# A change to a kernel

A Trainium2 kernel in raw Bass for eight cores. Each change is traced through the code before it is run; then its result is given, and at the end why.

## The inputs

From the reference program:

~~~python
kernel_name = 'mk_recurrent_d1_jaxref_2048_8c30a0'
def setup_inputs(seed: int = 0):
    np.random.seed(seed)
    _w = jnp.asarray
    def _L0_attn_setup():
        import jax, jax.numpy as jnp
        import numpy as np
        B, S, H, D = (2, 4096, 16, 128)
        HID = H * D
        C = 128
        EPS = 1e-06
        key = jax.random.key(seed)
        ks = jax.random.split(key, 9)
        sc = 0.02
        w = lambda k: jax.random.normal(k, (HID, HID), jnp.float32) * sc
        return {'x': jax.random.normal(ks[0], (B, S, HID), jnp.float32), 'Wq': w(ks[1]), 'bq': jnp.zeros((HID,), jnp.float32), 'Wk': w(ks[2]), 'bk': jnp.zeros((HID,), jnp.float32), 'Wv': w(ks[3]), 'bv': jnp.zeros((HID,), jnp.float32), 'Wo': w(ks[4]), 'bo': jnp.zeros((HID,), jnp.float32)}
    _L0_attn_in = _L0_attn_setup()
    def _L0_ffn_setup():
        import jax, jax.numpy as jnp
        import numpy as np
        EPS = 1e-05
        key = jax.random.key(seed)
        k1, k2 = jax.random.split(key)
        B, S, D_IN, D_OUT = (8, 2048, 2048, 2048)
        x = jax.random.normal(k1, (B, S, D_IN), dtype=jnp.float32)
        W = jax.random.normal(k2, (D_IN, D_OUT), dtype=jnp.float32)
        ln_w = jnp.ones((D_IN,), dtype=jnp.float32)
        ln_b = jnp.zeros((D_IN,), dtype=jnp.float32)
        return {'x': x, 'W': W, 'ln_w': ln_w, 'ln_b': ln_b}
    _L0_ffn_in = _L0_ffn_setup()
    _d = {
        "L0_attn_x": _L0_attn_in["x"],
        "L0_attn_Wq": _L0_attn_in["Wq"],
        "L0_attn_bq": _L0_attn_in["bq"],
        "L0_attn_Wk": _L0_attn_in["Wk"],
        "L0_attn_bk": _L0_attn_in["bk"],
        "L0_attn_Wv": _L0_attn_in["Wv"],
        "L0_attn_bv": _L0_attn_in["bv"],
        "L0_attn_Wo": _L0_attn_in["Wo"],
        "L0_attn_bo": _L0_attn_in["bo"],
        "L0_ffn_W": _L0_ffn_in["W"],
        "L0_ffn_ln_w": _L0_ffn_in["ln_w"],
        "L0_ffn_ln_b": _L0_ffn_in["ln_b"],
    }
    _x0 = _d["L0_attn_x"]
    _d["L0_attn_x"] = jax.random.normal(jax.random.fold_in(jax.random.key(seed), 1), (8, 4096, 2048), dtype=_x0.dtype)
    del _x0
    return _d
~~~

## The kernel

This version passes the check below. Parts that the changes do not touch are left out, as marked.

~~~python
import numpy as np
import ml_dtypes
from contextlib import ExitStack
import concourse.bass as bass
import concourse.mybir as mybir
from concourse.bass_utils import run_bass_kernel_spmd
F32 = mybir.dt.float32
BF16 = mybir.dt.bfloat16
AF = mybir.ActivationFunctionType
ALU = mybir.AluOpType
AX = mybir.AxisListType.X
S = 4096
D = 2048
H = 16
T = 1024
NP = S // T
NT = D // 128
MT = T // 128
EPS_LN = 1e-5
EPS_AT = 1e-6
N_CORES = 8
NG = 160
QK0 = 32
# ... lines 24 to 37 stand in the diff
        turn.append(("g", g))
# ... lines 39 to 46 stand in the diff
TURN = turn_of_banks()
PLACE = {what: k for k, what in enumerate(TURN)}
def unit(p, h, s):
    return (p * H + h) * 2 + s
def slot_units(t):
    hh, r = divmod(t, 4)
# ... lines 53 to 61 left out
def build_nc():
    nc = bass.Bass("TRN2", target_bir_lowering=False, dynamic_dma_scratch_size=8192)
    x_in = nc.dram_tensor("x", [S, D], F32, kind="ExternalInput")
# ... lines 65 to 74 left out
    lnb_in = nc.dram_tensor("lnb", [128, NT], F32, kind="ExternalInput")
    identb_in = nc.dram_tensor("identb", [128, 128], BF16, kind="ExternalInput")
    maskb_in = nc.dram_tensor("maskb", [128, 128], BF16, kind="ExternalInput")
    wscf = nc.dram_tensor("wscf", [4, 128, 8192], BF16, kind="Internal")
    with ExitStack() as ctx:
        e_ = ctx.enter_context
        def sb(name, shape, dt, cx=None):
            return (cx or ctx).enter_context(nc.sbuf_tensor(name, shape, dt))
        ring = [sb(f"ring{i}", [128, 8192], BF16) for i in range(3)]
        state = sb("state", [128, D], F32)
        c_b = sb("c_b", [128, D], F32)
        sg = [sb(f"sg{i}", [128, 512], BF16) for i in range(8)]
        brow = [sb(f"brow{i}", [128, 512], F32) for i in range(2)]
        xy = [sb(f"xy{i}", [128, 512], F32) for i in range(4)]
        identb = sb("identb_s", [128, 128], BF16)
        maskb = sb("maskb_s", [128, 128], BF16)
        ones_b = sb("ones_b", [128, 128], BF16)
        ones_f = sb("ones_f", [128, 128], F32)
        bq = sb("bq", [128, NT], F32)
# ... lines 94 to 101 stand in the diff
        lst = [sb(f"lst{i}", [128, 4], F32) for i in range(2)]
        r2 = sb("r2", [128, 2 * MT], F32)
        eps_ln = sb("eps_ln", [128, 1], F32)
# ... lines 105 to 111 left out
        with ExitStack() as cx:
            tf = [sb(f"tf{i}", [128, 512], F32, cx) for i in range(2)]
            to = [sb(f"to{i}", [128, 512], F32, cx) for i in range(2)]
            with ExitStack() as cy:
                qh = [sb(f"qh{i}", [128, T], BF16, cy) for i in range(2)]
                kh = [sb(f"kh{i}", [128, T], BF16, cy) for i in range(2)]
# ... lines 118 to 124 left out
            with ExitStack() as cy:
                xln = [sb(f"xln{i}", [128, D], F32, cy) for i in range(2)]
                xn = [sb(f"xn{i}", [128, D], BF16, cy) for i in range(2)]
                big = [sb(f"big{i}", [128, NT * T], BF16, cy) for i in range(2)]
                with ExitStack() as cz:
                    stg = [sb(f"stg{i}", [128, D], F32, cz) for i in range(2)]
                    tern = [sb(f"tern{i}", [128, D], BF16, cz) for i in range(4)]
# ... lines 132 to 148 stand in the diff
        s_br = [sem(f"br{i}") for i in range(2)]
        s_stg = [sem(f"stg{i}") for i in range(2)]
# ... lines 151 to 157 stand in the diff
        s_kv = sem("kv")
        s_z = sem("z")
        s_out = sem("out")
        s_aseq = sem("aseq")
        s_evq = sem("evq")
# ... lines 163 to 175 stand in the diff
        s_vev = sem("vev")
        s_fev = sem("fev")
        s_oev = sem("oev")
        s_yd = sem("yd")
# ... lines 180 to 186 left out
        s_nrm = sem("nrm")
        s_bn = sem("bn")
        s_xn = sem("xn")
# ... lines 190 to 196 stand in the diff
            return big[(2 * p + 1) % 3]
        def blocks(ap):
            return ap.rearrange("p (j c) -> p j c", c=128)
# ... lines 200 to 213 stand in the diff
                        "p (i t) -> p i t", t=T)[:, :, m * 128:(m + 1) * 128],
                    in_=xn[g % 2][:, :]).then_inc(s_xt[g % 2], 16)
            def load_bias(p, e):
                k = p * 8 + e
                if 2 <= e < 6:
                    sync.wait_ge(s_vev, p * 32 + (e - 1) * 8)
                elif e >= 6:
                    sync.wait_ge(s_oev, p * 32 + (e - 5) * 8)
                elif p > 0:
                    sync.wait_ge(s_oev, (p - 1) * 32 + (e + 3) * 8)
                src = (bv_in, bo_in)[e // 4]
                n = e % 4
                sync.dma_start(
                    out=brow[k % 2][:, :],
                    in_=src[0:1, n * 512:(n + 1) * 512].broadcast_to([128, 512])
                    ).then_inc(s_br[k % 2], 16)
            def load_piece(a, second):
                n, q = divmod(a, 4)
                k = a + 16 * second
                if second:
                    if a < 2:
# ... lines 235 to 242 stand in the diff
            def store_piece(b):
                n, q = divmod(b, 4)
                sync.wait_ge(s_wp, b + 1)
                sync.dma_start(out=wscf[n, :, q * D:(q + 1) * D],
                               in_=wpr[b % 2][:, 0:D]).then_inc(s_wst[b % 2], 16)
            def load_xr(p, n, m):
# ... lines 249 to 315 stand in the diff
                p, ci = divmod(c, NCHUNK)
                sl = c % 3
                if c >= 3:
                    gpsimd.wait_ge(s_mm, 8 * (c - 2))
                if ci < 4:
                    src = wv_in[ci, :, :]
                elif ci < 12:
                    src = wqk_in[ci - 4, :, :]
                elif ci % 2 == 0:
                    n = (ci - 12) // 2
                    src = wscf[n, :, :]
                    if p == 0:
                        gpsimd.wait_ge(s_wst[0], 16 * (2 * n + 2))
                        gpsimd.wait_ge(s_wst[1], 16 * (2 * n + 2))
                else:
                    src = wo_in[(ci - 12) // 2, :, :]
# ... lines 332 to 335 left out
            def store_y(k):
                pn, m = divmod(k, 8)
                p, n = divmod(pn, 4)
                g = p * MT + m
                gpsimd.wait_ge(s_yd, k + 1)
# ... lines 341 to 357 stand in the diff
        @block.scalar
        def _(scalar):
            chain = 0
            def chained(i):
                nonlocal chain
                chain += 1
                i.then_inc(s_aseq, 1)
                scalar.wait_ge(s_aseq, chain)
            def ln_rs(g):
                i = g % 2
                p, m = divmod(g, MT)
                r2c = (p % 2) * MT + m
                scalar.wait_ge(s_bn, g + 1)
                chained(scalar.activation(lst[i][:, 0:1], mv[i][:, 1:2], AF.Ln,
                                          bias=eps_ln[:, :]))
                scalar.activation(lst[i][:, 1:2], lst[i][:, 0:1], AF.Exp, scale=-0.5)
                chained(scalar.activation(lst[i][:, 2:3], lst[i][:, 0:1], AF.Exp,
                                          scale=-1.0))
                chained(scalar.activation(lst[i][:, 3:4], mv[i][:, 1:2], AF.Ln,
                                          bias=eps_ln[:, :], scale=lst[i][:, 2:3]))
                scalar.activation(r2[:, r2c:r2c + 1], lst[i][:, 3:4], AF.Exp,
                                  scale=-0.5).then_inc(s_r, 1)
            def evict_qk(p, t):
                h, r = divmod(t, 4)
                j = p * 64 + t
                b = (bq, bk)[r // 2]
                scalar.wait_ge(s_mm, p * NG + QK0 + t + 1)
                bank = pj[PLACE["g", p * NG + QK0 + t] % 4]
                if j >= 2:
                    scalar.wait_ge(s_kq, j - 1)
                if p > 0 and t < 2:
                    scalar.wait_ge(s_yd, p * 32)
                scalar.activation(ee[j % 2][:, :], bank[:, :], AF.Exp,
                                  bias=b[:, h:h + 1])
                scalar.activation(er[j % 2][:, :], bank[:, :], AF.Relu,
                                  bias=b[:, h:h + 1]).then_inc(s_evq, 1)
            def recip_z(u):
                scalar.wait_ge(s_z, u + 1)
                if u > 0:
                    scalar.wait_ge(s_nrm, u)
# ... lines 398 to 402 left out
            def state_first(u, h):
                if u % 2 == 1:
                    scalar.wait_ge(s_st, u)
                elif u >= 32:
# ... lines 407 to 409 left out
                scalar.copy(kvb[u % 2][:, 0:128], state[:, h * 128:(h + 1) * 128]
                            ).then_inc(s_s0, 1)
            def state_rest(u):
                scalar.wait_ge(s_ch, u + 1)
                scalar.copy(kvb[u % 2][:, 128:512], ch[:, :]).then_inc(s_s13, 1)
            def attention(p, t):
                z, a, kv = slot_units(t)
                if z:
                    recip_z(unit(p, *z))
                if a:
# ... lines 420 to 425 stand in the diff
                                  accum_out=wstat[:, a:a + 1]).then_inc(s_abs, 1)
            def weigh_piece(b):
                q = b % 4
                scalar.wait_ge(s_ter, b + 1)
                for i in range(4):
                    k = q * 4 + i
                    last = scalar.activation(
                        wpr[b % 2][:, i * 512:(i + 1) * 512],
# ... lines 434 to 485 stand in the diff
            def chained(i):
                nonlocal chain
                chain += 1
                i.then_inc(s_vseq, 1)
# ... lines 490 to 507 stand in the diff
                k = p * 8 + n
                vector.wait_ge(s_mm, p * NG + n * 8 + m + 1)
                if m == 0:
                    vector.wait_ge(s_br[k % 2], 16 * (k // 2 + 1))
                c0 = m * D + n * 512
                vector.tensor_tensor(vbuf(p)[:, c0:c0 + 512],
                                     pj[PLACE["g", p * NG + n * 8 + m] % 4][:, :],
                                     brow[k % 2][:, :], ALU.add).then_inc(s_vev, 1)
            def finish_qk(p, t):
                h, r = divmod(t, 4)
# ... lines 518 to 526 left out
                vector.scalar_tensor_tensor(
                    dst[:, s * 512:(s + 1) * 512], ee[j % 2][:, :], 1.0,
                    er[j % 2][:, :], ALU.min, ALU.add).then_inc(s_kq, 1)
# ... lines 530 to 535 left out
            def mask(u):
# ... lines 537 to 539 left out
                vector.tensor_tensor(
                    blocks(am[u % 2][:, :]), blocks(pa[:, :]),
                    maskb[:, :].unsqueeze(1).broadcast_to([128, 4, 128]),
                    ALU.mult).then_inc(s_am, 1)
            def sum_k(u, p, h, s):
# ... lines 545 to 548 left out
                vector.tensor_tensor_scan(cum[:, :], k, k, kc[:, h:h + 1],
                                          ALU.add, ALU.bypass).then_inc(s_scan, 1)
# ... lines 551 to 558 left out
            def states(u, h):
# ... lines 560 to 568 left out
                vector.tensor_tensor(ch[:, 256:384], ch[:, 128:256], kv[:, 256:384],
                                     ALU.add).then_inc(s_ch, 1)
# ... lines 571 to 574 left out
            def normalise(u, p, h, s):
                vector.wait_ge(s_out, u + 1)
                vector.wait_ge(s_rz, u + 1)
                vector.tensor_tensor(
                    bass.AP(vbuf(p), s * 4 * D + h * 128,
                            [[NT * T, 128], [D, 4], [1, 128]]),
                    blocks(po[:, :]), blocks(rz[:, :]), ALU.mult).then_inc(s_nrm, 1)
            def attention(p, t):
                z, a, kv = slot_units(t)
                if a:
                    u = unit(p, *a)
                    k_tokens(u)
                    mask(u)
                    sum_k(u, p, *a)
                if z:
                    normalise(unit(p, *z), p, *z)
                if kv:
                    u = unit(p, *kv)
                    states(u, kv[0])
                    q_sum_k(u, *kv)
# ... lines 595 to 597 left out
            def threshold_out():
                tot = pj[PLACE["scale", 0] % 4]
                vector.wait_ge(s_scl, 1)
                vector.tensor_scalar(thr[:, 0:1], tot[:, 0:1], 0.5 / (D * D), None,
                                     ALU.mult)
                vector.tensor_scalar(thr[:, 1:2], tot[:, 0:1], -0.5 / (D * D), None,
                                     ALU.mult).then_inc(s_thr, 1)
            def ternary(b):
                n, q = divmod(b, 4)
                k = 16 + b
# ... lines 608 to 614 stand in the diff
                vector.scalar_tensor_tensor(
                    tern[q][:, :], stg[k % 2][:, :], thr[:, 0:1], tern[q][:, :],
                    ALU.is_gt, ALU.subtract).then_inc(s_ter, 1)
            def evict_f(p, n, m):
                j = (p * 4 + n) * 8 + m
                i = FO0 + n * 16 + m
                vector.wait_ge(s_mm, p * NG + i + 1)
                if j >= 2:
                    vector.wait_ge(s_silu, j - 1)
                if p == 0 and m == 0:
                    vector.wait_ge(s_cb, n + 1)
                r2c = (p % 2) * MT + m
                vector.scalar_tensor_tensor(
                    tf[j % 2][:, :], pj[PLACE["g", p * NG + i] % 4][:, :], r2[:, r2c:r2c + 1],
                    c_b[:, n * 512:(n + 1) * 512], ALU.mult, ALU.add
                    ).then_inc(s_fev, 1)
            def evict_o(p, n, m):
# ... lines 632 to 634 left out
                vector.wait_ge(s_mm, p * NG + i + 1)
                if m == 0:
                    vector.wait_ge(s_br[k % 2], 16 * (k // 2 + 1))
                if j >= 2:
                    vector.wait_ge(s_yd, j - 1)
                vector.tensor_tensor(to[j % 2][:, :],
                                     pj[PLACE["g", p * NG + i] % 4][:, :],
                                     brow[k % 2][:, :], ALU.add).then_inc(s_oev, 1)
                vector.wait_ge(s_oev, j + 1)
                vector.wait_ge(s_silu, j + 1)
                chained(vector.tensor_tensor(to[j % 2][:, :], to[j % 2][:, :],
                                             sg[m][:, :], ALU.mult))
                vector.wait_ge(s_xr[j % 4], 16 * (j // 4 + 1))
                vector.tensor_tensor(xy[j % 4][:, :], to[j % 2][:, :], xy[j % 4][:, :],
                                     ALU.add).then_inc(s_yd, 1)
            vector.memset(eps_ln[:, :], EPS_LN)
            vector.memset(eps_at[:, :], EPS_AT)
            vector.memset(ones_b[:, :], 1.0)
# ... lines 653 to 684 stand in the diff
                        if t == SCALE_SLOT:
# ... lines 686 to 704 stand in the diff
                k = PLACE[what]
                if k >= 4:
# ... lines 707 to 714 stand in the diff
                        p, i = divmod(n, NG)
                        if i < QK0:
                            tensor.wait_ge(s_vev, p * 32 + i + 1)
                        elif i < FO0:
                            tensor.wait_ge(s_evq, p * 64 + i - QK0 + 1)
                        elif (i - FO0) % 16 < 8:
                            tensor.wait_ge(
                                s_fev, p * 32 + (i - FO0) // 16 * 8 + i % 8 + 1)
                        else:
                            tensor.wait_ge(
                                s_oev, p * 32 + (i - FO0) // 16 * 8 + i % 8 + 1)
                return pj[k % 4]
            def wait_chunk(c, j):
                tensor.wait_ge(s_w[c % 3][j], 16 * (c // 3 + 1))
            def rows(p, i, c, src, m):
                bank = take_bank(("g", p * NG + i))
                for k in range(NT):
                    if i % 8 == 0 and k % 4 == 0:
                        wait_chunk(c, k // 4)
                    last = tensor.matmul(
                        bank[:, :], src(k, m), ring[c % 3][:, k * 512:(k + 1) * 512],
                        start=(k == 0), stop=(k == NT - 1))
                last.then_inc(s_mm, 1)
            def columns(p, h, r, c):
                bank = take_bank(("g", p * NG + QK0 + h * 4 + r))
# ... lines 740 to 742 left out
                for k in range(NT):
                    if h % 2 == 0 and r % 2 == 0 and k % 8 == 0:
                        wait_chunk(c, r + k // 8)
                    last = tensor.matmul(
# ... lines 747 to 750 left out
                last.then_inc(s_mm, 1)
            def scores(u, p, h, s):
# ... lines 753 to 756 left out
                for j in range(4):
                    c0 = s * 512 + j * 128
                    last = tensor.transpose(pxt[u % 2][:, j * 128:(j + 1) * 128],
                                            k[:, c0:c0 + 128], identb[:, :])
                last.then_inc(s_kt, 1)
                if u > 0:
                    tensor.wait_ge(s_am, u)
                for j in range(4):
                    c0 = s * 512 + j * 128
                    last = tensor.matmul(pa[:, j * 128:(j + 1) * 128],
                                         k[:, c0:c0 + 128], q[:, c0:c0 + 128],
                                         start=True, stop=True)
                last.then_inc(s_a, 1)
            def outer(u, p, h, s):
                tensor.wait_ge(s_kft, u + 1)
                for j in range(4):
                    v0 = (s * 4 + j) * D + h * 128
                    last = tensor.matmul(px[u % 2][:, j * 128:(j + 1) * 128],
# ... lines 775 to 777 left out
                last.then_inc(s_kv, 1)
            def outputs(u, p, h, s):
# ... lines 780 to 787 left out
                if u > 0:
                    tensor.wait_ge(s_nrm, u)
                for j in range(4):
                    c0 = s * 512 + j * 128
                    v0 = (s * 4 + j) * D + h * 128
                    tensor.matmul(po[:, j * 128:(j + 1) * 128],
                                  kvb[u % 2][:, j * 128:(j + 1) * 128],
                                  q[:, c0:c0 + 128], start=True, stop=False)
                    last = tensor.matmul(po[:, j * 128:(j + 1) * 128],
# ... lines 797 to 799 left out
                last.then_inc(s_out, 1)
            def attention(p, t):
                z, a, kv = slot_units(t)
                if z:
                    outputs(unit(p, *z), p, *z)
                if a:
                    scores(unit(p, *a), p, *a)
                if kv:
                    outer(unit(p, *kv), p, *kv)
            def ternary(t):
                if t == SCALE_SLOT:
                    bank = take_bank(("scale", 0))
# ... lines 812 to 835 stand in the diff
                    return xbuf(p)[:, c0:c0 + 128]
# ... lines 837 to 866 stand in the diff
    if "nc" not in _NC_CACHE:
        _NC_CACHE["nc"] = build_nc()
    return _NC_CACHE["nc"]
def kernel(L0_attn_x, L0_attn_Wq, L0_attn_bq, L0_attn_Wk, L0_attn_bk,
# ... lines 871 to 874 left out
    def colmajor16(v):
        return np.ascontiguousarray(
            np.asarray(v, dtype=np.float32).reshape(NT, 128).T)
    def tiles(w, width):
        w = np.asarray(w, dtype=np.float32).reshape(NT, 128, D // width, width)
        return np.ascontiguousarray(w.transpose(2, 1, 0, 3)).reshape(
            D // width, 128, NT * width)
# ... lines 882 to 906 left out
~~~

## The check

Each version is built for the chip and then run in the instruction-level simulator with its race detector on. The run must end, and the outputs must be finite and agree with the reference within bounds. A version can fail by a data race, a semaphore race, a deadlock, NaN or inf, wrong values, a read of memory that it has not written, or a refusal by the build. The simulator fills memory that was never written with NaN and refuses most reads of bytes that still belong to an earlier tile.

## Change 1, to the kernel above

~~~diff
--- before.py
+++ after.py
@@ -24,14 +24,23 @@
 FO0 = 96
 NCHUNK = 20
 LAST_SLOT = 68
-SCALE_SLOT = 15
+SCALE_SLOT = 20
 def tern_slot(b):
-    return 17 + (11 * b) // 4
-def c_slot(n):
-    return tern_slot(4 * n + 3) + 2
+    return 22 + (19 * b) // 4
 TERN_AT = {tern_slot(b): b for b in range(16)}
-C_AT = {c_slot(n): n for n in range(4)}
-B_AT = {c_slot(n) + 1: n for n in range(4)}
+B_AT = {tern_slot(4 * n + 3) + 3: n for n in range(4)}
+def abs_step(a):
+    return 17 + 2 * a if a < 7 else QK0 + 2 * (a - 7) + 1
+ABS_AT = {abs_step(a): a for a in range(16)}
+def ln_step(p, m):
+    if p == 0:
+        return FO0 + 16 * (2 + m // 4) + 2 + 4 * (m % 4)
+    return FO0 + 16 * (m // 2) + 8 + 4 * (m % 2)
+LN_AT = [{ln_step(p, m): (p + 1) * MT + m for m in range(MT)} if p + 1 < NP else {}
+         for p in range(NP)]
+def of_fo(i):
+    n, m = divmod(i - FO0, 16)
+    return n, m % 8, m >= 8
 def turn_of_banks():
     turn = []
     for g in range(NP * NG):
@@ -39,8 +48,6 @@
         t = g - QK0
         if t == SCALE_SLOT:
             turn.append(("scale", 0))
-        if t in C_AT:
-            turn.append(("c", C_AT[t]))
         if t in B_AT:
             turn.append(("b", B_AT[t]))
     return turn
@@ -94,8 +101,6 @@
         bk = sb("bk", [128, NT], F32)
         lnw = sb("lnw_s", [128, NT], F32)
         lnb = sb("lnb_s", [128, NT], F32)
-        lnb3 = sb("lnb3", [128, 3 * NT], BF16)
-        lnr = sb("lnr", [128, 2 * NT], F32)
         kc = sb("kc", [128, H], F32)
         bst = [sb(f"bst{i}", [128, 24], F32) for i in range(2)]
         mv = [sb(f"mv{i}", [128, 2], F32) for i in range(2)]
@@ -132,17 +137,19 @@
                 with ExitStack() as cz:
                     wpr = [sb(f"wpr{i}", [128, 2 * D], BF16, cz) for i in range(2)]
                 big.append(sb("big2", [128, NT * T], BF16, cy))
-        c3 = xy[0]
+                xfirst = xln + stg
         pj = [e_(nc.psum_tensor(f"pj{i}", [128, 512], F32)) for i in range(4)]
         px = [e_(nc.psum_tensor(f"px{i}", [128, 512], F32)) for i in range(2)]
-        pxt = [t.ap().bitcast(BF16) for t in px]
         pa = e_(nc.psum_tensor("pa", [128, 512], F32))
         po = e_(nc.psum_tensor("po", [128, 512], F32))
+        pxt = [t.ap().bitcast(BF16) for t in px]
+        ptr = pxt + [t.ap().bitcast(BF16) for t in (pa, po)]
         def sem(name):
             return e_(nc.semaphore(name))
+        s_id = sem("id")
         s_ini = sem("ini")
         s_w = [[sem(f"w{i}_{j}") for j in range(4)] for i in range(3)]
-        s_x = [sem(f"x{i}") for i in range(2)]
+        s_x = [sem(f"x{i}") for i in range(4)]
         s_xt = [sem(f"xt{i}") for i in range(2)]
         s_xr = [sem(f"xr{i}") for i in range(4)]
         s_ys = [sem(f"ys{i}") for i in range(4)]
@@ -151,7 +158,7 @@
         s_wst = [sem(f"wst{i}") for i in range(2)]
         s_mm = sem("mm")
         s_scl = sem("scl")
-        s_cmm = sem("cmm")
+        s_tr = sem("tr")
         s_bmm = sem("bmm")
         s_kt = sem("kt")
         s_a = sem("a")
@@ -163,13 +170,15 @@
         s_silu = sem("silu")
         s_abs = sem("abs")
         s_wp = sem("wp")
-        s_c3 = sem("c3")
+        s_xc = sem("xc")
         s_cb = sem("cb")
         s_lnz = sem("lnz")
         s_rz = sem("rz")
         s_s0 = sem("s0")
         s_s13 = sem("s13")
         s_r = sem("r")
+        s_pseq = sem("pseq")
+        s_acc = sem("acc")
         s_vseq = sem("vseq")
         s_vini = sem("vini")
         s_kq = sem("kq")
@@ -190,7 +199,7 @@
         s_ter = sem("ter")
         s_wsum = sem("wsum")
         s_thr = sem("thr")
-        INI_ALL = 6 * 16
+        INI_ALL = 5 * 16
         def xbuf(p):
             return big[(2 * p) % 3]
         def vbuf(p):
@@ -200,14 +209,27 @@
         block = e_(nc.Block())
         @block.sync
         def _(sync):
+            def load_first(m):
+                if m >= 4:
+                    sync.wait_ge(s_xn, m - 3)
+                sync.dma_start(out=xfirst[m % 4][:, :],
+                               in_=x_in[m * 128:(m + 1) * 128, :]
+                               ).then_inc(s_x[m % 4], 16)
             def load_x(g):
-                if g >= 2:
-                    sync.wait_ge(s_xn, g - 1)
+                if g == MT:
+                    sync.wait_ge(s_wst[0], 8 * 16)
+                    sync.wait_ge(s_wst[1], 8 * 16)
+                    sync.wait_ge(s_acc, 16)
+                if g % MT == 0:
+                    sync.wait_ge(s_nrm, g // MT * 32)
+                sync.wait_ge(s_xn, g - 1)
                 sync.dma_start(out=xln[g % 2][:, :],
                                in_=x_in[g * 128:(g + 1) * 128, :]
                                ).then_inc(s_x[g % 2], 16)
             def transpose_x(g):
                 p, m = divmod(g, MT)
+                if m == 0 and p > 1:
+                    sync.wait_ge(s_mm, (p - 1) * NG)
                 sync.wait_ge(s_xn, g + 1)
                 sync.dma_start_transpose(
                     out=xbuf(p)[:, :].rearrange(
@@ -235,8 +257,11 @@
                         sync.wait_ge(s_abs, 15 + a)
                     else:
                         sync.wait_ge(s_wst[a % 2], 16 * (a // 2))
+                        sync.wait_ge(s_acc, a - 1)
                 elif a >= 2:
                     sync.wait_ge(s_abs, a - 1)
+                else:
+                    sync.wait_ge(s_xn, MT)
                 sync.dma_start(out=stg[k % 2][:, :],
                                in_=wf_in[n, :, q * D:(q + 1) * D]
                                ).then_inc(s_stg[k % 2], 16)
@@ -249,67 +274,55 @@
                 k = (p * 4 + n) * 8 + m
                 if k >= 4:
                     sync.wait_ge(s_ys[k % 4], 16 * (k // 4))
-                elif k == 0:
-                    sync.wait_ge(s_cb, 4)
                 g = p * MT + m
                 sync.dma_start(out=xy[k % 4][:, :],
                                in_=x_in[g * 128:(g + 1) * 128, n * 512:(n + 1) * 512]
                                ).then_inc(s_xr[k % 4], 16)
-            load_x(0)
-            load_x(1)
-            load_bias(0, 0)
-            load_bias(0, 1)
-            for m in range(MT):
-                transpose_x(m)
-                if m + 2 < MT:
-                    load_x(m + 2)
-            for p in range(NP):
-                if p == 0:
-                    for a in range(4):
-                        load_piece(a, 0)
-                load_bias(p, 2)
-                if p == 0:
-                    for a in range(4, 8):
-                        load_piece(a, 0)
-                load_bias(p, 3)
-                if p == 0:
-                    for a in range(8, 16):
-                        load_piece(a, 0)
-                load_bias(p, 4)
-                load_bias(p, 5)
-                if p == 0:
+            def ternary(i):
+                t = i - QK0
+                if i in ABS_AT and ABS_AT[i] >= 2:
+                    load_piece(ABS_AT[i], 0)
+                if i == 15:
+                    sync.wait_ge(s_mm, 14)
+                    load_piece(0, 0)
+                    load_piece(1, 0)
+                if t == SCALE_SLOT - 1:
                     load_piece(0, 1)
                     load_piece(1, 1)
-                    for b in range(16):
-                        store_piece(b)
-                        if b + 2 < 16:
-                            load_piece(b + 2, 1)
-                for n in range(4):
-                    for m in range(4):
+                if t - 1 in TERN_AT:
+                    store_piece(TERN_AT[t - 1])
+                if t - 4 in TERN_AT and TERN_AT[t - 4] + 2 < 16:
+                    load_piece(TERN_AT[t - 4] + 2, 1)
+            load_first(0)
+            load_first(1)
+            load_bias(0, 0)
+            load_first(2)
+            load_first(3)
+            load_bias(0, 1)
+            for m in range(4, MT):
+                load_first(m)
+            for p in range(NP):
+                for i in range(NG):
+                    if p == 0:
+                        ternary(i)
+                    if i in (8, 16, 24, 32):
+                        load_bias(p, i // 8 + 1)
+                    if i < FO0:
+                        continue
+                    n, m, o = of_fo(i)
+                    if not o and m < 4:
                         load_xr(p, n, m)
-                    g = (p + 1) * MT + 2 * n
-                    if p + 1 < NP:
-                        if n == 0:
-                            sync.wait_ge(s_nrm, (p + 1) * 32)
-                        if n == 0 and p == 0:
-                            sync.wait_ge(s_wst[0], 8 * 16)
-                            sync.wait_ge(s_wst[1], 8 * 16)
-                            sync.wait_ge(s_cmm, 4)
-                        load_x(g)
-                        load_x(g + 1)
-                    load_xr(p, n, 4)
-                    if p + 1 < NP:
-                        if n == 0 and p > 0:
-                            sync.wait_ge(s_mm, p * NG)
-                        transpose_x(g)
-                    for m in range(5, 8):
-                        load_xr(p, n, m)
-                    if p + 1 < NP:
-                        transpose_x(g + 1)
-                    if n < 2:
-                        load_bias(p, 6 + n)
-                    elif p + 1 < NP:
-                        load_bias(p + 1, n - 2)
+                    if o and 2 <= m < 6:
+                        load_xr(p, n, m + 2)
+                    if i + 5 in LN_AT[p]:
+                        load_x(LN_AT[p][i + 5])
+                    if i - 2 in LN_AT[p]:
+                        transpose_x(LN_AT[p][i - 2])
+                    if o and m == 7:
+                        if n < 2:
+                            load_bias(p, 6 + n)
+                        elif p + 1 < NP:
+                            load_bias(p + 1, n - 2)
         @block.gpsimd
         def _(gpsimd):
             def load_chunk(c):
@@ -341,17 +354,49 @@
                 gpsimd.dma_start(
                     out=y_out[g * 128:(g + 1) * 128, n * 512:(n + 1) * 512],
                     in_=xy[k % 4][:, :]).then_inc(s_ys[k % 4], 16)
-            for c in range(NP * NCHUNK + 2):
-                if c < NP * NCHUNK:
-                    load_chunk(c)
-                p, ci = divmod(c - 2, NCHUNK)
-                if c >= 3 and (ci - 1) % 2 == 1 and ci - 1 >= 13:
-                    store_y((p * 4 + (ci - 14) // 2) * 8 + 7)
-                if c >= 3 and ci == 0 and p > 0:
-                    store_y((p * 4 - 1) * 8 + 7)
-                if c >= 2 and ci >= 13 and ci % 2 == 1:
-                    for m in range(7):
-                        store_y((p * 4 + (ci - 13) // 2) * 8 + m)
+            chain = 0
+            def chained(i):
+                nonlocal chain
+                chain += 1
+                i.then_inc(s_pseq, 1)
+                gpsimd.wait_ge(s_pseq, chain)
+            def constants(b):
+                n, q = divmod(b, 4)
+                acc = c_b[:, n * 512:(n + 1) * 512]
+                gpsimd.wait_ge(s_ter, b + 1)
+                part = [stg[b % 2][:, 1024 + 512 * i:1536 + 512 * i] for i in range(2)]
+                for i in range(4):
+                    k = q * 4 + i
+                    piece = tern[q][:, i * 512:(i + 1) * 512]
+                    if k == 0:
+                        chained(gpsimd.tensor_scalar(acc, piece, lnb[:, 0:1], None,
+                                                     ALU.mult))
+                        continue
+                    chained(gpsimd.tensor_scalar(part[i % 2], piece, lnb[:, k:k + 1],
+                                                 None, ALU.mult))
+                    last = gpsimd.tensor_tensor(acc, acc, part[i % 2], ALU.add)
+                    if i < 3:
+                        chained(last)
+                last.then_inc(s_acc, 1)
+                gpsimd.wait_ge(s_acc, b + 1)
+            load_chunk(0)
+            gpsimd.wait_ge(s_xn, 3)
+            load_chunk(1)
+            gpsimd.wait_ge(s_mm, 6)
+            load_chunk(2)
+            gpsimd.wait_ge(s_ini, INI_ALL)
+            for p in range(NP):
+                for i in range(NG):
+                    if p == 0 and i - 1 - QK0 in TERN_AT:
+                        constants(TERN_AT[i - 1 - QK0])
+                    c = p * NCHUNK + (i + 1) // 8 + 2
+                    if i % 8 == 7 and c < NP * NCHUNK:
+                        load_chunk(c)
+                    k = p * NG + i - 1
+                    if k > FO0 and (k % NG == NG - 1 or i - 1 >= FO0):
+                        n, m, o = of_fo(k % NG)
+                        if o:
+                            store_y((k // NG * 4 + n) * 8 + m)
             store_y(NP * 32 - 1)
             for i in range(4):
                 gpsimd.wait_ge(s_ys[i], 16 * (NP * 32 // 4))
@@ -420,6 +465,13 @@
                     state_first(unit(p, *a), a[0])
                 if kv:
                     state_rest(unit(p, *kv))
+            def silu(p, n, m):
+                j = (p * 4 + n) * 8 + m
+                scalar.wait_ge(s_fev, j + 1)
+                if j >= 8:
+                    scalar.wait_ge(s_yd, j - 7)
+                scalar.activation(sg[m][:, :], tf[j % 2][:, :], AF.Silu
+                                  ).then_inc(s_silu, 1)
             def abs_piece(a):
                 scalar.wait_ge(s_stg[a % 2], 16 * (a // 2 + 1))
                 scalar.activation(stg[a % 2][:, :], stg[a % 2][:, :], AF.Abs,
@@ -434,52 +486,54 @@
                         tern[q][:, i * 512:(i + 1) * 512], AF.Copy,
                         scale=lnw[:, k:k + 1])
                 last.then_inc(s_wp, 1)
-            def ternary(t):
+            def ternary(i):
+                t = i - QK0
+                if i in ABS_AT:
+                    abs_piece(ABS_AT[i])
                 if t - 1 in TERN_AT:
                     weigh_piece(TERN_AT[t - 1])
-                if t in C_AT:
-                    n = C_AT[t]
-                    scalar.wait_ge(s_cmm, n + 1)
-                    if n > 0:
-                        scalar.wait_ge(s_bmm, n)
-                    scalar.copy(c3[0:3, :], pj[PLACE["c", n] % 4][0:3, :]
-                                ).then_inc(s_c3, 1)
                 if t in B_AT:
                     n = B_AT[t]
                     scalar.wait_ge(s_bmm, n + 1)
                     scalar.copy(c_b[:, n * 512:(n + 1) * 512],
                                 pj[PLACE["b", n] % 4][:, :]).then_inc(s_cb, 1)
-            scalar.dma_start(out=identb[:, :], in_=identb_in[:, :]).then_inc(s_ini, 16)
+            def copy_x(m):
+                for half in range(2):
+                    scalar.wait_ge(s_tr, 2 * m + half + 1)
+                    last = scalar.copy(
+                        xbuf(0)[:, :].rearrange("p (i t) -> p i t", t=T)[
+                            :, half * 8:half * 8 + 8, m * 128:(m + 1) * 128],
+                        blocks(ptr[(2 * m + half) % 4][:, :]))
+                last.then_inc(s_xc, 1)
+            scalar.dma_start(out=identb[:, :], in_=identb_in[:, :]).then_inc(s_id, 16)
             scalar.dma_start(out=maskb[:, :], in_=maskb_in[:, :]).then_inc(s_ini, 16)
             scalar.dma_start(out=bq[:, :], in_=bq_in[:, :]).then_inc(s_ini, 16)
             scalar.dma_start(out=bk[:, :], in_=bk_in[:, :]).then_inc(s_ini, 16)
             scalar.dma_start(out=lnw[:, :], in_=lnw_in[:, :]).then_inc(s_ini, 16)
             scalar.dma_start(out=lnb[:, :], in_=lnb_in[:, :]).then_inc(s_ini, 16)
             scalar.wait_ge(s_vini, 1)
+            ln_rs(0)
+            ln_rs(1)
             for m in range(MT):
-                ln_rs(m)
+                copy_x(m)
+                if m + 2 < MT:
+                    ln_rs(m + 2)
             scalar.wait_ge(s_ini, INI_ALL)
-            for a in range(16):
-                abs_piece(a)
             for p in range(NP):
-                for t in range(64):
-                    evict_qk(p, t)
-                    attention(p, t)
+                for i in range(NG):
+                    t = i - QK0
+                    if QK0 <= i < FO0:
+                        evict_qk(p, t)
+                    if 0 <= t <= LAST_SLOT:
+                        attention(p, t)
+                    if i >= FO0:
+                        n, m, o = of_fo(i)
+                        if not o:
+                            silu(p, n, m)
                     if p == 0:
-                        ternary(t)
-                for n in range(4):
-                    for m in range(MT):
-                        j = (p * 4 + n) * 8 + m
-                        if n == 0 and 64 + m <= LAST_SLOT:
-                            attention(p, 64 + m)
-                        scalar.wait_ge(s_fev, j + 1)
-                        if j >= 8:
-                            scalar.wait_ge(s_yd, j - 7)
-                        scalar.activation(sg[m][:, :], tf[j % 2][:, :], AF.Silu
-                                          ).then_inc(s_silu, 1)
-                    if p + 1 < NP:
-                        ln_rs((p + 1) * MT + 2 * n)
-                        ln_rs((p + 1) * MT + 2 * n + 1)
+                        ternary(i)
+                    if i in LN_AT[p]:
+                        ln_rs(LN_AT[p][i])
         @block.vector
         def _(vector):
             chain = 0
@@ -490,18 +544,26 @@
                 vector.wait_ge(s_vseq, chain)
             def ln_stats(g):
                 i = g % 2
-                vector.wait_ge(s_x[i], 16 * (g // 2 + 1))
+                if g < MT:
+                    xs = xfirst[g % 4]
+                    vector.wait_ge(s_x[g % 4], 16 * (g // 4 + 1))
+                else:
+                    xs = xln[i]
+                    vector.wait_ge(s_x[i], 16 * (2 + (g - MT) // 2 + 1))
                 for j in range(4):
                     last = vector.bn_stats(bst[i][:, j * 6:(j + 1) * 6],
-                                           xln[i][:, j * 512:(j + 1) * 512])
+                                           xs[:, j * 512:(j + 1) * 512])
                 chained(last)
                 vector.bn_aggr(mv[i][:, :], bst[i][:, :]).then_inc(s_bn, 1)
             def ln_apply(g):
                 i = g % 2
+                xs = xfirst[g % 4] if g < MT else xln[i]
                 vector.wait_ge(s_r, g + 1)
-                if g >= 2:
-                    vector.wait_ge(s_xt[i], 16 * (g // 2))
-                vector.tensor_scalar(xn[i][:, :], xln[i][:, :], mv[i][:, 0:1],
+                if 2 <= g < MT + 2:
+                    vector.wait_ge(s_tr, 2 * (g - 1))
+                elif g >= MT + 2:
+                    vector.wait_ge(s_xt[i], 16 * ((g - MT) // 2))
+                vector.tensor_scalar(xn[i][:, :], xs[:, :], mv[i][:, 0:1],
                                      lst[i][:, 1:2], ALU.subtract, ALU.mult
                                      ).then_inc(s_xn, 1)
             def evict_v(p, n, m):
@@ -608,7 +670,7 @@
                 vector.wait_ge(s_stg[k % 2], 16 * (k // 2 + 1))
                 vector.wait_ge(s_thr, 1)
                 if n > 0:
-                    vector.wait_ge(s_cmm, n)
+                    vector.wait_ge(s_acc, b - 3)
                     vector.wait_ge(s_wp, b - 3)
                 chained(vector.tensor_scalar(tern[q][:, :], stg[k % 2][:, :],
                                              thr[:, 1:2], None, ALU.is_lt))
@@ -653,32 +715,29 @@
             vector.memset(ones_f[:, :], 1.0)
             vector.memset(kc[:, :], 0.0)
             vector.memset(state[:, :], 0.0).then_inc(s_vini, 1)
-            vector.wait_ge(s_vini, 1)
             ln_stats(0)
+            ln_stats(1)
             ln_apply(0)
             vector.wait_ge(s_ini, INI_ALL)
-            split = lnb3[:, :].rearrange("p (i c) -> p i c", c=3)
-            rest = [lnr[:, 0:NT], lnr[:, NT:2 * NT]]
-            chained(vector.tensor_copy(split[:, :, 0], lnb[:, :]))
-            chained(vector.tensor_tensor(rest[0], lnb[:, :], split[:, :, 0],
-                                         ALU.subtract))
-            chained(vector.tensor_copy(split[:, :, 1], rest[0]))
-            chained(vector.tensor_tensor(rest[1], rest[0], split[:, :, 1],
-                                         ALU.subtract))
-            vector.tensor_copy(split[:, :, 2], rest[1]).then_inc(s_vini, 1)
-            ln_stats(1)
-            ln_apply(1)
             for p in range(NP):
-                for n in range(4):
-                    for m in range(MT):
-                        if p == 0 and n == 0 and m + 2 < MT:
-                            ln_stats(m + 2)
-                        evict_v(p, n, m)
-                        if p == 0 and n == 0 and m + 2 < MT:
-                            ln_apply(m + 2)
-                for t in range(64):
-                    attention(p, t)
-                    finish_qk(p, t)
+                for i in range(NG):
+                    t = i - QK0
+                    if p == 0 and i + 2 < MT:
+                        ln_stats(i + 2)
+                    if p == 0 and i + 1 < MT:
+                        ln_apply(i + 1)
+                    if i < QK0:
+                        evict_v(p, i // 8, i % 8)
+                    if 0 <= t <= LAST_SLOT:
+                        attention(p, t)
+                    if QK0 <= i < FO0:
+                        finish_qk(p, t)
+                    if i >= FO0:
+                        n, m, o = of_fo(i)
+                        if o:
+                            evict_o(p, n, m)
+                        else:
+                            evict_f(p, n, m)
                     if p == 0:
                         if t == SCALE_SLOT - 1:
                             threshold()
@@ -686,19 +745,10 @@
                             threshold_out()
                         if t in TERN_AT:
                             ternary(TERN_AT[t])
-                for n in range(4):
-                    for m in range(MT):
-                        if n == 0 and 64 + m <= LAST_SLOT:
-                            attention(p, 64 + m)
-                        evict_f(p, n, m)
-                    g = (p + 1) * MT + 2 * n
-                    for m in range(MT):
-                        evict_o(p, n, m)
-                        if p + 1 < NP:
-                            if m == 0 or m == 4:
-                                ln_stats(g + m // 4)
-                            if m == 1 or m == 5:
-                                ln_apply(g + m // 4)
+                    if i in LN_AT[p]:
+                        ln_stats(LN_AT[p][i])
+                    if i - 1 in LN_AT[p]:
+                        ln_apply(LN_AT[p][i - 1])
         @block.tensor
         def _(tensor):
             def take_bank(what):
@@ -707,8 +757,6 @@
                     kind, n = TURN[k - 4]
                     if kind == "scale":
                         tensor.wait_ge(s_thr, 1)
-                    elif kind == "c":
-                        tensor.wait_ge(s_c3, n + 1)
                     elif kind == "b":
                         tensor.wait_ge(s_cb, n + 1)
                     else:
@@ -812,24 +860,28 @@
                     tensor.wait_ge(s_wsum, 1)
                     tensor.matmul(bank[:, 0:1], ones_f[:, :], wsum[:, :],
                                   start=True, stop=True).then_inc(s_scl, 1)
-                if t in C_AT:
-                    n = C_AT[t]
-                    bank = take_bank(("c", n))
-                    tensor.wait_ge(s_ter, 4 * n + 4)
-                    for k in range(NT):
-                        c0 = (k % 4) * 512
-                        last = tensor.matmul(bank[0:3, :], lnb3[:, k * 3:(k + 1) * 3],
-                                             tern[k // 4][:, c0:c0 + 512],
-                                             start=(k == 0), stop=(k == NT - 1))
-                    last.then_inc(s_cmm, 1)
                 if t in B_AT:
                     n = B_AT[t]
                     bank = take_bank(("b", n))
-                    tensor.wait_ge(s_c3, n + 1)
-                    tensor.matmul(bank[:, :], ones_f[0:3, :], c3[0:3, :],
+                    tensor.wait_ge(s_acc, 4 * n + 4)
+                    tensor.matmul(bank[:, :], ones_f[:, :],
+                                  c_b[:, n * 512:(n + 1) * 512],
                                   start=True, stop=True).then_inc(s_bmm, 1)
-            tensor.wait_ge(s_ini, INI_ALL)
-            tensor.wait_ge(s_vini, 2)
+            def transpose_x(m):
+                tensor.wait_ge(s_xn, m + 1)
+                if m >= 2:
+                    tensor.wait_ge(s_xc, m - 1)
+                for half in range(2):
+                    bank = ptr[(2 * m + half) % 4]
+                    for k in range(8):
+                        c0 = (half * 8 + k) * 128
+                        last = tensor.transpose(bank[:, k * 128:(k + 1) * 128],
+                                                xn[m % 2][:, c0:c0 + 128],
+                                                identb[:, :])
+                    last.then_inc(s_tr, 1)
+            tensor.wait_ge(s_vini, 1)
+            tensor.wait_ge(s_id, 16)
+            transpose_x(0)
             for p in range(NP):
                 def xtile(k, m):
                     c0 = k * T + m * 128
@@ -837,30 +889,33 @@
                 def otile(k, m):
                     c0 = m * D + k * 128
                     return vbuf(p)[:, c0:c0 + 128]
-                c0 = p * NCHUNK
-                for n in range(4):
-                    for m in range(MT):
-                        if n == 0:
-                            g = p * MT + m
+                for i in range(NG):
+                    t = i - QK0
+                    c = p * NCHUNK + i // 8
+                    if i < MT:
+                        if p == 0:
+                            if i + 1 < MT:
+                                transpose_x(i + 1)
+                            tensor.wait_ge(s_xc, i + 1)
+                        else:
+                            g = (p - 1) * MT + i
                             tensor.wait_ge(s_xt[g % 2], 16 * (g // 2 + 1))
-                        rows(p, n * 8 + m, c0 + n, xtile, m)
-                for t in range(64):
-                    h, r = divmod(t, 4)
-                    columns(p, h, r, c0 + 4 + h // 2)
-                    if t == 4:
+                    if i == QK0 + 4:
                         tensor.wait_ge(s_vev, (p + 1) * 32)
-                    attention(p, t)
+                    if i == FO0 + 8:
+                        tensor.wait_ge(s_nrm, (p + 1) * 32)
+                    if i < QK0:
+                        rows(p, i, c, xtile, i % 8)
+                    elif i < FO0:
+                        columns(p, t // 4, t % 4, c)
+                    elif of_fo(i)[2]:
+                        rows(p, i, c, otile, i % 8)
+                    else:
+                        rows(p, i, c, xtile, i % 8)
+                    if 0 <= t <= LAST_SLOT:
+                        attention(p, t)
                     if p == 0:
                         ternary(t)
-                for n in range(4):
-                    for m in range(MT):
-                        rows(p, FO0 + n * 16 + m, c0 + 12 + 2 * n, xtile, m)
-                        if n == 0 and 64 + m <= LAST_SLOT:
-                            attention(p, 64 + m)
-                    if n == 0:
-                        tensor.wait_ge(s_nrm, (p + 1) * 32)
-                    for m in range(MT):
-                        rows(p, FO0 + n * 16 + 8 + m, c0 + 13 + 2 * n, otile, m)
     return nc
 _NC_CACHE = {}
 def _get_nc():
~~~

### Trace

1. Hunks in order.
 - Constants: `SCALE_SLOT = 20`, `tern_slot` spacing 19/4, `B_AT`, `ABS_AT`, `LN_AT`, `of_fo`. The "c" entries leave `TURN`.
 - SBUF: `lnb3`, `lnr` and `c3` go. `xfirst = xln + stg` and `ptr` (`px`, `pa`, `po` as BF16) come.
 - Semaphores: `s_id`, four `s_x`, `s_tr`, `s_xc`, `s_pseq`, `s_acc` are added. `s_cmm` and `s_c3` go. `INI_ALL` becomes 80.
 - sync: `load_first`, new waits in `load_x`, `transpose_x` and `load_piece`, and one step loop over `i`.
 - gpsimd: `constants(b)` accumulates into `c_b`, with part buffers in `stg`; chunk loads and y stores go per step.
 - scalar: `silu`, `copy_x`, a step loop.
 - vector: new `s_x`, `s_tr` and `s_xt` counts; `s_acc` for `tern` reuse; a step loop.
 - tensor: the "b" matmul reads `c_b`; `transpose_x` on the PE for p = 0; a step loop.

2. Setup counts. Do the initial waits match? Five DMAs increment `s_ini` (maskb, bq, bk, lnw, lnb), giving 80 = `INI_ALL`. identb increments `s_id`, and tensor waits for 16. `vector.wait_ge(s_vini, 1)` is removed, but `ln_apply(0)` waits `s_r` 1, and scalar raises that only after its own `wait_ge(s_vini, 1)`. Later vector reads of `kc` and `state` are therefore ordered after the memsets.

3. Can the first trips start? Vector runs stats 0, stats 1, apply 0, then at i=0 stats 2, apply 1 and `evict_v(0,0,0)`. Tensor runs transpose 0, then transpose 1 (needs `s_xn` 2), then waits `s_xc` 1. Scalar runs ln_rs 0, ln_rs 1, copy 0, then ln_rs 2 (`s_bn` 3, given by stats 2). Only chunk 0 is needed for i=0. Chunk 1 waits `s_xn` 3, which apply 2 gives at i=1. The start moves.

4. Buffers in the prologue. `load_first(4)` refills `xfirst[0]` after `s_xn` 1, which is the end of apply 0. `ptr[(2m+half)%4]` is reused by tile m after `s_xc` m-1, the end of tile m-2's copies. `xn[m%2]` is rewritten after `s_tr` 2(g-1): for g=2 that is 2, both halves of tile 0. `ln_rs(2)` overwrites `lst[0]` only after `s_bn` 3, which vector raises after apply 0 in its in-order queue. `stg` leaves `xfirst` duty through `sync.wait_ge(s_xn, MT)`.

5. `constants`. Part buffers are the upper half of `stg[b%2]`, written after `s_ter` b+1. The next load of that buffer waits `s_acc` a-1, where the earlier user is b = a-2. `tern[q]` is rewritten after `s_acc` b-3 and `s_wp` b-3, the end of piece b-4. The multiply-to-add and accumulator dependencies are chained on `s_pseq`; the last add is covered by `gpsimd.wait_ge(s_acc, b + 1)`. All operands are in SBUF, so GpSimd may access them.

6. Ternary positions. tern_slot(b) = 22 + 19b//4 gives 22, 26, 31, 36 for b=0..3, then 88 for b=14. For b=15, 285//4 = 71, so the slot is 93, step i = 125. B_AT slots are 39, 58, 77 and 96, and the last is i = 128. `evict_f` for n=3 starts at i = 144, so `s_cb` 4 has come by then. The abs pieces end at step 49, before the scale at 52.

7. sync and the stores. `if t - 1 in TERN_AT: store_piece(...)` issues piece 14 at t=89 (i=121) and piece 15 at t=94, which is i = 126.

8. When does sync first call `load_x`? For p=0, `ln_step(0, 0)` = 96 + 16·2 + 2 = 130. `if i + 5 in LN_AT[p]` fires at i = 125 with g = 8 = MT. That call opens with
 `sync.wait_ge(s_wst[0], 8 * 16)` and `sync.wait_ge(s_wst[1], 8 * 16)`.
 Does the store of piece 15 precede it on sync? At i=125, `ternary(125)` has t=93, and t-1 = 92 is not in TERN_AT (…, 88, 93). Nothing is stored there. Pieces 1, 3, …, 13 have been stored on `s_wst[1]`, seven stores, value 112. The eighth is issued only at i=126, behind the wait for 128 on the same queue. `s_wst` is incremented only in `store_piece`, and sync is its only caller. The sync sequencer executes the wait before anything behind it, so it stays there.

9. Is 93 right? Recomputed: 19·15 = 285 and 285 = 4·71 + 1; 22 + 71 = 93. QK0 = 32, so step 125. FO0 = 96 and ln_step's first value is 130, less 5 is 125. The two meet in the same step, one before the store. The cycle holds on every schedule.

10. Consequence. sync can no longer issue `load_xr` for later tiles, so vector stops in `evict_o` at `s_xr`. `load_x(8)` never comes either, so vector's `ln_stats(8)` at step 130 could not run. Everything behind waits for ever.

11. Remaining places: do the transposes of p=0 all occur? LN_AT[0] is 130, 134, 138, 142, 146, 150, 154, 158. `if i - 2 in LN_AT[p]` would need i = 160 for g = 15, but `range(NG)` ends at 159. `transpose_x(15)` is never issued. Tensor at p=1, i=7 takes g=7 and waits `s_xt[1]` for 64, while g = 9, 11, 13 give 48. This is a second hang, independent of the first and later. For p ≥ 1 the last step is 156, so i = 158 exists.

12. Could a race come first? PSUM use in the prologue and the first `scores` is separated by `s_xc` 8 at i=7. The "b" bank is released by `s_cb`. The `c_b` read waits `s_acc` 4n+4, and its overwrite waits `s_bmm`. No unordered pair was found among the printed lines before step 125; some attention lines are left out, and they keep their relative order.

13. Weighing. The earliest certain fault is sync waiting at step 125 for a store that it issues itself at step 126. The missing transpose of g = 15 would hang the kernel again at p=1. Both give the same kind of failure. The forecast is a deadlock in the first part, with no output finished.

Verdict before the run: it deadlocks (chance of passing: 2 in 100).

### Result

The version deadlocked.

~~~text
DeadlockException: Deadlock detected!
simulate(): machine quiescent with 5 timeline(s) still parked — deadlock:
  Core 0: SP waits for an instruction of its own.
  Core 0: SP is stuck at I-208 (EventSemaphore, just after kernel.py:278): wst1 (Sem133) is 112 and must be >= 128. SP I-214 (DMACopy, kernel.py:271) would add 16, but comes 6 instructions after this wait, on the same engine.
  Core 0: PE is stuck at I-14744 (EventSemaphore, just before kernel.py:782): fev (Sem161) is 19 and must be >= 20. DVE I-6177 (TensorScalarPtr, kernel.py:689) would add 1, but comes 9 instructions after I-6168, where DVE is stuck; 108 more instructions would add to it.
  Core 0: PL is stuck at I-977 (EventSemaphore, just before kernel.py:346): wst1 (Sem133) is 112 and must be >= 128. SP I-214 (DMACopy, kernel.py:271) would add 16, but comes 6 instructions after I-208, where SP is stuck.
  Core 0: DVE is stuck at I-6168 (EventSemaphore, just before kernel.py:554): x0 (Sem114) is 32 and must be >= 48. SP I-212 (DMACopy, kernel.py:226) would add 16, but comes 4 instructions after I-208, where SP is stuck; 11 more instructions would add to it.
  Core 0: ACT is stuck at I-2357 (EventSemaphore, just before kernel.py:416): bn (Sem172) is 8 and must be >= 9. DVE I-6174 (BNStatsAggregate, kernel.py:557) would add 1, but comes 6 instructions after I-6168, where DVE is stuck; 23 more instructions would add to it.
~~~

## Trying a fix

Step 8 found it: SP stops at I-208, `wst1` 112 below 128, because `i + 5 in LN_AT[p]` puts `load_x(8)` before the eighth odd store, I-214. Step 11's missing `transpose_x(15)` is mended too. Leads 4 and 1 put these calls at steps 126 and 159.

~~~diff
--- before.py
+++ after.py
@@ -315,8 +315,8 @@
                     if o and 2 <= m < 6:
                         load_xr(p, n, m + 2)
-                    if i + 5 in LN_AT[p]:
-                        load_x(LN_AT[p][i + 5])
-                    if i - 2 in LN_AT[p]:
-                        transpose_x(LN_AT[p][i - 2])
+                    if i + 4 in LN_AT[p]:
+                        load_x(LN_AT[p][i + 4])
+                    if i - 1 in LN_AT[p]:
+                        transpose_x(LN_AT[p][i - 1])
                     if o and m == 7:
                         if n < 2:
~~~

At step 126 `ternary(i)` issues the store of piece 15 before `load_x(8)` waits for it. The last transpose follows at step 159, where vector applies tile 15, so `s_xt[1]` reaches 64. The earlier transpose wait needs only residual tiles already requested by sync. For later p, `load_x` at step 100 waits for normalisation that vector finishes there. The risk is an unseen fault in the later blocks, which the deadlock hid, or in left-out lines. Chance of passing: 85 in 100.

The patched version passed the check.

The pass confirms that both hangs are gone; no run tested either offset alone, and the patched version was not run on a chip. The patch cures the faults. It gives up one step of load lead, and sync reaches the transpose waits a step earlier, also for p ≥ 1, where the old offsets fitted; offsets chosen by p would spare those blocks. "needs only residual tiles" is too narrow: applying a tile also needs its x load, issued earlier.

## Why change 1 failed

The deciding rule comes from the code and the message: a queue cannot pass a wait whose increment it issues later. In the passing kernel before the change, the loop with `store_piece(b)` over all 16 pieces preceded the two waits for `8 * 16`. For the second fault, the offset must keep the last call inside `range(NG)`. A chip would likely hang too, since the code gives the semaphore no other incrementer; this was not run.

The trace in hindsight. The forecast was right, and step 8 decided it. Step 10 has a false part: "vector stops in `evict_o` at `s_xr`". At step 125 sync issues `load_xr(0, 1, 7)` before `load_x(8)`, so n = 1 is supplied. Vector stops in `ln_stats(8)` at step 130, with `s_x[0]` at 32 and 48 needed; `fev` at 19 fits the three calls of `evict_f` in steps 128 to 130. Step 13's "no output finished" is false as well: sync reached the wait only after `load_xr(0, 1, 7)`, which needs `s_ys[3]` at 48, so the y stores of k = 3, 7 and 11 had completed; only the output as a whole was unfinished. Step 11's second fault recounts correctly, but no run showed it, since the first hang came earlier; in the patched version the last transpose falls at step 159. Step 12 rested partly on left-out attention lines. The pass of the patched version shows no race in it, but was no separate test of the failing one.

To carry over. When separate per-engine streams are merged into one step loop, compare, for each wait on a queue, the step of the wait with the step at which that same queue issues the last increment it needs, and their order where both fall in one step, and check that every offset such as `i - 2` still falls inside the loop's range.
